# A change to a kernel

A Trainium2 kernel in Tile for eight cores. Each change is traced through the code before it is run; then its result is given, and at the end why.

## The inputs

From the reference program:

~~~python
kernel_name = 'mk_xattn_seq_d2_seqx_r8_f164f6'
~~~

The reference program's inputs, by name, type and shape, before any split over the cores:

~~~text
x: bfloat16 [8, 256, 160]
ctx_768: bfloat16 [8, 512, 96]
L0_xattn_n1_g: bfloat16 [160]
L0_xattn_n1_b: bfloat16 [160]
L0_xattn_q1: bfloat16 [160, 160]
L0_xattn_k1: bfloat16 [160, 160]
L0_xattn_v1: bfloat16 [160, 160]
L0_xattn_o1_w: bfloat16 [160, 160]
L0_xattn_o1_b: bfloat16 [160]
L0_xattn_n2_g: bfloat16 [160]
L0_xattn_n2_b: bfloat16 [160]
L0_xattn_q2: bfloat16 [160, 160]
L0_xattn_k2: bfloat16 [96, 160]
L0_xattn_v2: bfloat16 [96, 160]
L0_xattn_o2_w: bfloat16 [160, 160]
L0_xattn_o2_b: bfloat16 [160]
L0_xattn_n3_g: bfloat16 [160]
L0_xattn_n3_b: bfloat16 [160]
L0_xattn_ff_w1: bfloat16 [160, 1280]
L0_xattn_ff_b1: bfloat16 [1280]
L0_xattn_ff_w2: bfloat16 [640, 160]
L0_xattn_ff_b2: bfloat16 [160]
L1_xattn_Wq: bfloat16 [160, 160]
L1_xattn_Wk: bfloat16 [96, 160]
L1_xattn_Wv: bfloat16 [96, 160]
L1_xattn_Wq_ca: bfloat16 [4, 160]
L1_xattn_Wk_ca: bfloat16 [96, 160]
L1_xattn_Wv_ca: bfloat16 [96, 160]
L1_xattn_Wout: bfloat16 [160, 160]
L1_xattn_b_out: bfloat16 [160]
~~~

## The kernel

This version passes the check below.

~~~python
from concourse import mybir
import concourse.bass as bass
BF = mybir.dt.bfloat16
F32 = mybir.dt.float32
I32 = mybir.dt.int32
ACTF = mybir.ActivationFunctionType
ALU = mybir.AluOpType
AX = mybir.AxisListType
ET = mybir.EngineType
def input_shard_spec():
    b = ("core_a", "core_b", "hbm")
    return {"x": (b, None, None), "ctx_768": (b, None, None)}
def kernel(tc, ins, outs):
    nc = tc.nc
    out = outs[0]
    L0 = lambda n: ins["L0_xattn_" + n]
    L1 = lambda n: ins["L1_xattn_" + n]
    S8 = 8.0 ** -0.5
    S20 = 20.0 ** -0.5
    G = nc.gpsimd
    V = nc.vector
    A = nc.scalar
    with (
        tc.tile_pool(name="sb", bufs=1) as sb,
        tc.tile_pool(name="pp", bufs=4) as pp,
        tc.psum_pool(name="ps", bufs=1) as psp,
    ):
        def T(name, shape, dt=BF):
            return sb.tile(shape, dt, name=name)
        cnt = [0, 0]
        def PB(bank, shape, dt=F32):
            cnt[0] += 1
            return psp.tile(shape, dt, name="b%d_%d" % (bank, cnt[0]), offset=2048 * bank)
        def MS(shape, dt=F32):
            return PB(7, shape, dt)
        def AV(shape=(128, 512), dt=F32):
            return PB(6, list(shape), dt)
        def SC():
            cnt[1] ^= 1
            return PB(3 - 3 * cnt[1], [128, 3, 512])
        def mm(o, l, r, start=True, stop=True, **kw):
            nc.tensor.matmul(o, l, r, start=start, stop=stop, **kw)
        with tc.manual_schedule(engines={ET.PE, ET.DVE, ET.Activation, ET.Pool}):
            def wload(name, src, bias=None):
                t = T(name, [81 if bias is not None else 80, 2, src.shape[1]])
                SP.dma_start(out=t[0:80], in_=src.rearrange("(k p) n -> p k n", p=80))
                if bias is not None:
                    SP.dma_start(out=t[80:81, 1, :], in_=bias.rearrange("(o n) -> o n", o=1))
                return t
            def gbload(n):
                t = T(n + "gb_b", [80, 2, 2])
                with nc.allow_non_contiguous_dma(reason="tiny"):
                    SP.dma_start(out=t[:, 0, :], in_=L0(n + "_g").rearrange("(k p) -> p k", p=80))
                    SP.dma_start(out=t[:, 1, :], in_=L0(n + "_b").rearrange("(k p) -> p k", p=80))
                return t, T(n + "gb", [80, 2, 2], F32)
            def load(name, src):
                t = T(name, list(src.shape))
                SP.dma_start(out=t[:], in_=src[:, :])
                return t
            SP = nc.sync
            x = T("x", [128, 2, 160])
            SP.dma_start(out=x[:], in_=ins["x"][0].rearrange("(p h) d -> p h d", h=2))
            ctx = T("ctx", [128, 4, 96])
            A.dma_start(out=ctx[:], in_=ins["ctx_768"][0].rearrange("(p t) d -> p t d", t=4))
            k2 = T("k2", [96, 160])
            A.dma_start(out=k2[:], in_=L0("k2")[:, :])
            q1 = wload("q1", L0("q1"))
            gb1b, gb1 = gbload("n1")
            k1 = wload("k1", L0("k1"))
            v1 = wload("v1", L0("v1"))
            v2 = load("v2", L0("v2"))
            o1 = wload("o1", L0("o1_w"), L0("o1_b"))
            gb2b, gb2 = gbload("n2")
            q2 = wload("q2", L0("q2"))
            wk = load("wk", L1("Wk"))
            wv = load("wv", L1("Wv"))
            wq = wload("wq", L1("Wq"))
            ca = T("ca", [4, 96])
            SP.dma_start(out=ca[:], in_=ins["ctx_768"][0, 508:512, :])
            wqca = load("wqca", L1("Wq_ca"))
            wkca = load("wkca", L1("Wk_ca"))
            wvca = load("wvca", L1("Wv_ca"))
            wo = wload("wo", L1("Wout"), L1("b_out"))
            o2 = wload("o2", L0("o2_w"), L0("o2_b"))
            gb3b, gb3 = gbload("n3")
            w1 = wload("w1", L0("ff_w1"), L0("ff_b1"))
            w2 = T("w2", [128, 5, 160])
            SP.dma_start(out=w2[:], in_=L0("ff_w2").rearrange("(k p) n -> p k n", p=128))
            b2z = T("b2z", [81, 160])
            nhalf = T("nhalf", [128, 1], F32)
            V.memset(nhalf[:], -0.5)
            warm = T("warm", [128, 1], F32)
            A.activation(warm[:], nhalf[:], ACTF.Exp)
            pid = T("pidx", [128, 1], I32)
            G.iota(pid[:], pattern=[[0, 1]], base=0, channel_multiplier=1)
            lid = T("lidx", [128, 4], I32)
            G.iota(lid[:], pattern=[[1, 4]], base=0, channel_multiplier=0)
            ident = T("ident", [128, 128])
            G.memset(ident[:], 0.0)
            G.affine_select(out=ident[:], in_=ident[:], compare_op=ALU.not_equal, fill=1.0, base=0,
                            pattern=[[-1, 128]], channel_multiplier=1)
            pl = T("plh", [128, 1], I32)
            V.tensor_scalar(pl[:], pid[:], 31, 3, ALU.bitwise_and, ALU.logical_shift_right)
            plf = T("plf", [128, 1], F32)
            V.tensor_copy(plf[:], pl[:])
            mask = T("mask", [128, 4], F32)
            V.tensor_scalar(mask[:], lid[:], plf[:, 0:1], None, ALU.is_equal)
            def ln_stats(xin, n):
                st = T("st" + n, [128, 6], F32)
                mv = T("mv" + n, [128, 2], F32)
                rs = T("rs" + n, [128, 1], F32)
                V.bn_stats(st[:], xin)
                V.bn_aggr(mv[:], st[:])
                V.tensor_scalar(rs[:], mv[:, 1:2], 1e-5, None, ALU.add)
                G.tensor_tensor(rs[:], rs[:], nhalf[:], ALU.pow)
                return mv, rs
            def ln_norm(xin, n, mv, rs):
                xn = T("xn" + n, [128, 160])
                V.tensor_scalar(xn[:], xin, mv[:, 0:1], rs[:, 0:1], ALU.subtract, ALU.mult)
                return xn
            def transp80(src, pt, ident_n=128):
                for k in range(2):
                    nc.tensor.transpose(pt[:, k, :], src[:, 80 * k:80 * k + 80], ident[:ident_n, :ident_n])
            def ln_hT(xn, gb, hT, cols, banks):
                if len(banks) == 1:
                    pt = PB(banks[0], [80, 2, 128], BF)
                    ps = [pt[:, 0, :], pt[:, 1, :]]
                else:
                    ps = [PB(bk, [80, 128], BF)[:] for bk in banks]
                for k in range(2):
                    nc.tensor.transpose(ps[k], xn[:, 80 * k:80 * k + 80], ident[:])
                for k in range(2):
                    if k < len(banks) - 1:
                        A.activation(hT[0:80, k, cols], ps[k], ACTF.Identity, bias=gb[:, 1, k:k + 1], scale=gb[:, 0, k:k + 1])
                    else:
                        V.tensor_scalar(hT[0:80, k, cols], ps[k], gb[:, 0, k:k + 1], gb[:, 1, k:k + 1], ALU.mult, ALU.add)
            reps = {}
            def rep(w, name):
                r = T(name, [80, 2, 4, 32])
                G.tensor_copy(r[:], w[0:80, :, None, 128:160].to_broadcast([80, 2, 4, 32]))
                reps[id(w)] = r
            def wblk(w, k, blk):
                if blk == 0:
                    return w[0:80, k, 0:128]
                return reps[id(w)][:, k].rearrange("p a b -> p (a b)")
            def projT(ps, w, blk, hT, cols):
                for k in range(2):
                    mm(ps, wblk(w, k, blk), hT[0:80, k, cols], start=(k == 0), stop=(k == 1))
            def qmask(ps, dst):
                V.tensor_tensor(dst, ps[:, None, :].to_broadcast([128, 4, 128]),
                                mask[:, :, None].to_broadcast([128, 4, 128]), ALU.mult)
            ctxT = T("ctxT", [96, 512])
            kT2 = T("kT2", [128, 2, 512])
            va2 = T("va2", [128, 4, 20, 9])
            V.memset(va2[:, :, :, 8:9], 1.0)
            va1 = T("va1", [128, 2, 20, 9])
            V.memset(va1[:, :, :, 8:9], 1.0)
            va3 = T("va3", [128, 4, 8, 21])
            V.memset(va3[:, :, :, 20:21], 1.0)
            h1T = T("h1T", [80, 2, 256])
            kT1 = T("kT1", [128, 2, 256])
            qm1 = [T("qm1%d" % hf, [128, 2, 4, 128]) for hf in range(2)]
            h0, h1 = slice(0, 128), slice(128, 256)
            pt = PB(0, [96, 512], BF)
            for t in range(4):
                nc.tensor.transpose(pt[:, 128 * t:128 * t + 128], ctx[:, t, :], ident[:])
            A.copy(ctxT[:], pt[:])
            stats = [ln_stats(x[:, hf, :], "1%d" % hf) for hf in range(2)]
            k2r = T("k2r", [96, 4, 32])
            G.tensor_copy(k2r[:], k2[:, None, 128:160].to_broadcast([96, 4, 32]))
            rep(q1, "q1r")
            rep(k1, "k1r")
            xns = [ln_norm(x[:, hf, :], "1%d" % hf, *stats[hf]) for hf in range(2)]
            V.tensor_copy(gb1[:], gb1b[:])
            ln_hT(xns[0], gb1, h1T, h0, (1, 2))
            pk2 = PB(3, [128, 512])
            mm(pk2[:], k2[:, 0:128], ctxT[:])
            ln_hT(xns[1], gb1, h1T, h1, (4, 5))
            pq0, pk0, pq1 = PB(6, [128, 128]), PB(7, [128, 256]), PB(0, [128, 128])
            projT(pq0[:], q1, 0, h1T, h0)
            projT(pk0[:], k1, 0, h1T, slice(0, 256))
            projT(pq1[:], q1, 1, h1T, h0)
            A.copy(kT2[:, 0, :], pk2[:])
            qmask(pq0[:], qm1[0][:, 0])
            A.copy(kT1[:, 0, :], pk0[:])
            qmask(pq1[:], qm1[0][:, 1])
            cnt[1] = 1
            def front():
                ps = MS([128, 256])
                projT(ps[:], k1, 1, h1T, slice(0, 256))
                V.tensor_copy(kT1[:, 1, :], ps[:])
                ps = AV([128, 320])
                for jt in range(2):
                    for k in range(2):
                        mm(ps[:, 160 * jt:160 * jt + 160], h1T[:, k, 128 * jt:128 * jt + 128], v1[0:80, k, :], start=(k == 0), stop=(k == 1))
                V.tensor_copy(va1[:, :, :, 0:8], ps[:].rearrange("p (t h d) -> p t h d", t=2, d=8))
            def rest1():
                for blk in range(2):
                    ps = MS([128, 128])
                    projT(ps[:], q1, blk, h1T, h1)
                    qmask(ps[:], qm1[1][:, blk])
                    yield 1
                ps = MS([128, 512])
                mm(ps[:], k2r[:].rearrange("p a b -> p (a b)"), ctxT[:])
                V.tensor_copy(kT2[:, 1, :], ps[:])
            def values(bank, w, va, d):
                ps = PB(bank, [128, 2, 512])
                for t in range(4):
                    mm(ps[:, t // 2, 160 * (t % 2):160 * (t % 2) + 160], ctxT[:, 128 * t:128 * t + 128], w[:])
                A.copy(va[:, :, :, 0:d].rearrange("p (c t) h d -> p c (t h) d", c=2), ps[:, :, 0:320].rearrange("p c (u d) -> p c u d", d=d))
            class Att:
                def __init__(self, units, smat, avmat, scale, fin, excl=True):
                    self.units, self.smat, self.avmat, self.scale, self.fin = units, smat, avmat, scale, fin
                    self.av, self.first, self.excl = None, True, excl
            tasks = []
            def spawn(gen, at=None, excl=True):
                try:
                    t = [gen, next(gen), at is not None, excl]
                    tasks.insert(len(tasks) if at is None else at, t)
                    return t
                except StopIteration:
                    pass
            def step(t):
                try:
                    t[1] = next(t[0])
                except StopIteration:
                    tasks.remove(t)
            def pull():
                free, ran = True, False
                for i, t in enumerate(list(tasks)):
                    if t[1] > 0:
                        t[1] -= 1
                        if i == 0 and t[1] < 2:
                            free = not t[3]
                    elif free and not ran:
                        step(t)
                        ran = t[3] or not t[2]
            def lazy(gen):
                yield 0
                yield from gen
            def finish(t):
                while t in tasks:
                    step(t)
            def finish_all():
                while tasks:
                    step(tasks[0])
            def groups_of(a):
                gs = [a.units[i:i + 3] for i in range(0, len(a.units), 3)]
                return [Group(a, us, i == len(gs) - 1) for i, us in enumerate(gs)]
            class Group:
                def __init__(self, a, us, last):
                    self.a, self.us, self.last = a, us, last
                def scores(self):
                    self.sc = SC()
                    for s, u in enumerate(self.us):
                        self.a.smat(u, self.sc[:, s, :])
                def consume(self):
                    self.p = pp.tile([128, 3, 512], BF, name="p")
                    m = len(self.us)
                    A.activation(self.p[:, 0:m, :], self.sc[:, 0:m, :], ACTF.Exp, scale=self.a.scale)
                def post(self):
                    a = self.a
                    if a.av is None:
                        a.av = AV([128, 512], F32)
                    for s, u in enumerate(self.us):
                        a.avmat(u, self.p[:, s, :], a)
                    if self.last:
                        spawn(a.fin(a.av), sum(t[2] for t in tasks), a.excl)
            def stream(items, pre=None, hooks={}):
                n = len(items)
                for it in items[0:2]:
                    it.scores()
                if pre:
                    pre()
                for g, it in enumerate(items):
                    it.consume()
                    last = getattr(it, "last", False)
                    if last:
                        it.post()
                    if g + 2 < n:
                        items[g + 2].scores()
                    if not last and not (g + 1 < n and getattr(items[g + 1], "last", False)):
                        pull()
                    if not last:
                        it.post()
                    if g < n - 1 and not (getattr(items[g + 1], "last", False)):
                        pull()
                    if g in hooks:
                        hooks[g]()
            def attn8(qm, kT, va, njt, fin, excl=True):
                units = []
                for kk in range(njt):
                    units += [(rg, kk, rg, 0) for rg in range(4)]
                units += [(4, jt, jt % 4, 1) for jt in range(njt)]
                def smat(u, o):
                    g, jt, rg, blk = u
                    r = slice(32 * rg, 32 * rg + 32)
                    mm(o, kT[r, blk, 128 * jt:128 * jt + 128], qm[r, blk, :, :].rearrange("p a b -> p (a b)"))
                def avmat(u, p, a):
                    g, jt, rg, blk = u
                    for lh in range(4):
                        h = 4 * g + lh
                        mm(a.av[:, 9 * h:9 * h + 9], p[:, 128 * lh:128 * lh + 128], va[:, jt, h, :],
                           start=a.first, stop=True, skip_group_check=True)
                        a.first = False
                return Att(units, smat, avmat, S8, fin, excl)
            RL = T("RL", [128, 104], F32)
            G.memset(RL[:], 1.0)
            rcol = {"10": 0, "11": 20, "20": 40, "21": 60, "30": 80, "ca": 88, "31": 96}
            def norm(av, H, d, n, P=128):
                a3 = av[:P, 0:H * (d + 1)].rearrange("p (h e) -> p h e", e=d + 1)
                rl = RL[:P, rcol[n]:rcol[n] + H]
                V.reciprocal(rl, a3[:, :, d])
                o = T("on" + n, [P, H, d])
                V.tensor_tensor(o[:], a3[:, :, 0:d], rl[:, :, None].to_broadcast([P, H, d]), ALU.mult)
                return o[:].rearrange("p h e -> p (h e)")
            rep(q2, "q2r")
            G.memset(b2z[:], 0.0)
            SP.dma_start(out=b2z[80:81, :], in_=L0("ff_b2").rearrange("(o n) -> o n", o=1))
            def gap20(w, name, rows):
                g = T(name, [rows, 8, 32])
                G.memset(g[:], 0.0)
                G.tensor_copy(g[:, :, 0:20], w[:].rearrange("p (h d) -> p h d", d=20))
                return g[:].rearrange("p h e -> p (h e)")
            kT3 = T("kT3", [128, 2, 512])
            wkg = gap20(wk, "wkg", 96)
            sel = T("sel", [80, 4, 32])
            G.memset(sel[:], 0.0)
            G.affine_select(out=sel[:], in_=sel[:], compare_op=ALU.not_equal, fill=1.0, base=0,
                            pattern=[[-20, 4], [-1, 32]], channel_multiplier=1)
            G.memset(sel[:, :, 20:32], 0.0)
            E = T("E", [96, 2, 128])
            G.memset(E[:], 1.0)
            G.affine_select(out=E[:], in_=E[:], compare_op=ALU.is_ge, fill=0.0, base=0,
                            pattern=[[95, 2], [190, 128]], channel_multiplier=-255)
            G.affine_select(out=E[:], in_=E[:], compare_op=ALU.is_ge, fill=0.0, base=254,
                            pattern=[[-95, 2], [-190, 128]], channel_multiplier=255)
            hmask = T("hmask", [80, 2, 8])
            G.memset(hmask[:], 1.0)
            G.affine_select(out=hmask[:], in_=hmask[:], compare_op=ALU.is_ge, fill=0.0, base=0,
                            pattern=[[80, 2], [-20, 8]], channel_multiplier=1)
            G.affine_select(out=hmask[:], in_=hmask[:], compare_op=ALU.is_ge, fill=0.0, base=19,
                            pattern=[[-80, 2], [20, 8]], channel_multiplier=-1)
            wqg = T("wqg", [128, 2, 8, 32])
            G.memset(wqg[:], 0.0)
            xg = T("xg", [128, 2, 8, 32])
            G.memset(xg[:], 0.0)
            G.memset(xg[:, :, :, 20:21], 1.0)
            qcn = T("qcn", [96, 8, 32])
            qcT = T("qcT", [128, 2, 96])
            wqT = T("wqT", [80, 2, 160])
            kb = T("kb", [80, 2, 8, 4])
            vb = T("vb", [80, 2, 8, 4])
            Mt = T("Mt", [80, 2, 32])
            Nt = T("Nt", [32, 160])
            wqcag = gap20(wqca, "wqcag", 4)
            caT = ctxT[:].rearrange("p (t j) -> p t j", j=128)[:, :, 127]
            oTs = {}
            for n in ("10", "11", "20", "21", "30", "31"):
                oTs[n] = T("oT" + n, [81, 2, 128])
                G.memset(oTs[n][64:81, 1, :], 1.0)
            def otrans(o, n):
                pt = MS([80, 2, 128], BF)
                transp80(o, pt)
                V.tensor_copy(oTs[n][0:80], pt[:])
                return oTs[n]
            def oproj(oT, w, res, xo, bank=7):
                ps = PB(bank, [128, 160])
                mm(ps[:], oT[0:80, 0, :], w[0:80, 0, :], True, False)
                mm(ps[:], oT[0:81, 1, :], w[0:81, 1, :], False, True)
                V.tensor_tensor(xo, ps[:], res, ALU.add)
            def chain(av, n, w, res, xo, gb, gbb, hT, banks, lazily=False):
                if lazily:
                    yield 0
                o = norm(av, 20, 8, n)
                yield 0
                oT = otrans(o, n)
                yield 0
                oproj(oT, w, res, xo)
                mv, rs = ln_stats(xo, n + "n")
                if gbb is not None:
                    V.tensor_copy(gb[:], gbb[:])
                yield 3
                xn = ln_norm(xo, n + "n", mv, rs)
                ln_hT(xn, gb, hT, slice(0, 128), banks)
                yield 0
            x1 = [T("x1%d" % h, [128, 160], F32) for h in range(2)]
            x2 = [T("x2%d" % h, [128, 160], F32) for h in range(2)]
            x3 = [T("x3%d" % h, [128, 160], F32) for h in range(2)]
            h2T = [T("h2T%d" % h, [80, 2, 128]) for h in range(2)]
            qm2 = [T("qm2%d" % h, [128, 2, 4, 128]) for h in range(2)]
            h3T = [T("h3T%d" % h, [81, 2, 128]) for h in range(2)]
            for h in range(2):
                G.memset(h3T[h][64:81, 1, :], 1.0)
            chain1_ready = []
            def chain1(hf):
                def f(av):
                    yield from chain(av, "1%d" % hf, o1, x[:, hf, :], x1[hf][:], gb2, gb2b if hf == 0 else None, h2T[hf], ((7, 2), (7,))[hf], hf == 1)
                    for blk in range(2):
                        ps = MS([128, 128])
                        projT(ps[:], q2, blk, h2T[hf], slice(0, 128))
                        qmask(ps[:], qm2[hf][:, blk])
                        if blk == 0:
                            chain1_ready.append(hf)
                            yield 1
                return f
            def chain2(hf):
                def f(av):
                    yield from chain(av, "2%d" % hf, o2, x1[hf][:], x2[hf][:], gb3, gb3b if hf == 0 else None, h3T[hf], ((7,), (7, 5))[hf])
                return f
            spawn_rest = lambda: (front(), spawn(lazy(rest1())))
            stream([g for hf in range(2) for g in groups_of(attn8(qm1[hf], kT1, va1, 2, chain1(hf)))], pre=spawn_rest)
            cA, cB = [t for t in tasks if t[2]]
            for t in [t for t in tasks if not t[2]]:
                finish(t)
            lo = 3 * cnt[1]
            pks = [PB(lo + 2 * b, [128, 512]) for b in range(2)]
            mm(pks[0][:], wkg[:, 0:128], ctxT[:])
            step(cA)
            A.copy(kT3[:, 0, :], pks[0][:])
            values(3 - lo, wv, va3, 20)
            step(cA)
            mm(pks[1][:], wkg[:, 128:256], ctxT[:])
            A.copy(kT3[:, 1, :], pks[1][:])
            values(lo, v2, va2, 8)
            step(cB)
            cnt[1] ^= 1
            def prepare():
                ps = MS([128, 320])
                for blk in range(2):
                    mm(ps[:, 160 * blk:160 * blk + 160], sel[:].rearrange("p a b -> p (a b)"), wq[:, blk, :])
                V.tensor_copy(wqg[:, :, :, 0:20], ps[:].rearrange("p (b h d) -> p b h d", b=2, d=20))
                yield 0
                ps = MS([96, 256])
                mm(ps[:], ca[:], wqcag)
                V.tensor_scalar(qcn[:].rearrange("p h e -> p (h e)"), ps[:], S20, None, ALU.mult)
                yield 0
                both = MS([80, 512])
                pt = both[:, 0:160].bitcast(BF).rearrange("p (a n) -> p a n", a=2)
                ps = both[:, 160:176].rearrange("p (i k t) -> p i k t", i=2, k=2)
                for a in range(2):
                    for b in range(2):
                        nc.tensor.transpose(pt[:, a, 80 * b:80 * b + 80], wq[:, b, 80 * a:80 * a + 80], ident[:80, :80])
                for i, w in enumerate((wkca, wvca)):
                    for k in range(2):
                        mm(ps[:, i, k, :], w[:, 80 * k:80 * k + 80], caT)
                V.tensor_copy(wqT[:], pt)
                for i, dst in enumerate((kb, vb)):
                    V.tensor_tensor(dst[:], ps[:, i, :, None, :].to_broadcast([80, 2, 8, 4]),
                                    hmask[:, :, :, None].to_broadcast([80, 2, 8, 4]), ALU.mult)
            def token_weights(bank):
                pt, pm, pn = PB(bank, [128, 2, 96], BF), PB(bank + 1, [80, 2, 32]), PB(bank + 2, [32, 160])
                for blk in range(2):
                    nc.tensor.transpose(pt[:, blk, :], qcn[:, 4 * blk:4 * blk + 4, :].rearrange("p h e -> p (h e)"), ident[:96, :96])
                for b in range(2):
                    for a in range(2):
                        mm(pm[:, b, :], wqT[:, a, 80 * b:80 * b + 80], kb[:, a, :, :].rearrange("p h t -> p (h t)"), start=(a == 0), stop=(a == 1))
                for a in range(2):
                    mm(pn[:], vb[:, a, :, :].rearrange("p h t -> p (h t)"), wo[0:80, a, :], start=(a == 0), stop=(a == 1))
                def leave():
                    A.copy(Nt[:], pn[:])
                    A.copy(qcT[:], pt[:])
                    A.activation(Mt[:], pm[:], ACTF.Copy, scale=S20)
                return leave
            class FF1:
                def __init__(self, hf, bank):
                    self.hf, self.g, self.a = hf, PB(bank, [128, 2, 512]), PB(bank + 2, [128, 512])
                    self.ge, self.ff, self.f4 = T("ge%d" % hf, [128, 640]), T("ff%d" % hf, [128, 512]), T("f4%d" % hf, [128, 128])
                def mms(self, lo, hi):
                    gf = self.g[:].rearrange("p a b -> p (a b)")
                    for i in range(lo, hi):
                        f = (5, 6, 7, 8, 9, 4, 0, 1, 2, 3)[i]
                        d = gf[:, 128 * i:128 * i + 128] if i < 6 else self.a[:, 128 * (i - 6):128 * (i - 6) + 128]
                        h = h3T[self.hf]
                        mm(d, w1[0:80, 0, 128 * f:128 * f + 128], h[0:80, 0, :], True, False)
                        mm(d, w1[0:81, 1, 128 * f:128 * f + 128], h[0:81, 1, :], False, True)
                def gelu(self):
                    A.activation(self.ge[:], self.g[:].rearrange("p a b -> p (a b)")[:, 0:640], ACTF.Gelu)
                def mult(self):
                    V.tensor_tensor(self.ff[:], self.a[:], self.ge[:, 0:512], ALU.mult)
                def mult_pool(self):
                    av = T("av%d" % self.hf, [128, 512])
                    A.copy(av[:], self.a[:])
                    G.tensor_tensor(self.ff[:], av[:], self.ge[:, 0:512], ALU.mult)
                def mult2(self):
                    V.tensor_tensor(self.f4[:], self.g[:, 1, 128:256], self.ge[:, 512:640], ALU.mult)
            xgT = T("xgT", [128, 2, 256])
            qT3 = T("qT3", [128, 2, 256])
            mnx = [T("mnx%d" % h, [96, 2, 4], F32) for h in range(2)]
            def ff2(fm):
                hf = fm.hf
                ps = AV([128, 160], F32)
                mm(ps[:], h3T[hf][0:81, 1, :], b2z[:], True, False)
                for f in range(4):
                    mm(ps[:], fm.ff[:, 128 * f:128 * f + 128], w2[:, f, :], start=False, stop=False)
                yield
                mm(ps[:], fm.f4[:], w2[:, 4, :], start=False, stop=True)
                V.tensor_tensor(xg[:, hf, :, 0:20], ps[:].rearrange("p (h d) -> p h d", d=20),
                                x2[hf][:].rearrange("p (h d) -> p h d", d=20), ALU.add)
                yield
                V.tensor_tensor(x3[hf][:], ps[:], x2[hf][:], ALU.add)
                yield
            def xtrans(hf, bank=7):
                cols = slice(128 * hf, 128 * hf + 128)
                pt = PB(bank, [128, 2, 128], BF)
                for blk in range(2):
                    nc.tensor.transpose(pt[:, blk, :], xg[:, hf, 4 * blk:4 * blk + 4, :].rearrange("p h e -> p (h e)"), ident[:])
                (A.copy if hf == 0 else V.tensor_copy)(xgT[:, :, cols], pt[:])
            def qproj3(hf, copy):
                cols = slice(128 * hf, 128 * hf + 128)
                ps = MS([128, 2, 128])
                for cb in range(2):
                    for rb in range(2):
                        mm(ps[:, cb, :], wqg[:, rb, 4 * cb:4 * cb + 4, :].rearrange("p h e -> p (h e)"), xgT[:, rb, cols],
                           start=(rb == 0), stop=(rb == 1))
                copy(qT3[:, :, cols], ps[:])
            def ca_scores(hf, banks):
                cols = slice(128 * hf, 128 * hf + 128)
                ps = [PB(b, [96, 2, 128]) for b in banks]
                for blk in range(2):
                    for lh in range(4):
                        r = slice(32 * lh, 32 * lh + 32)
                        mm(ps[lh][:, blk, :], qcT[r, blk, :], xgT[r, blk, cols])
                return [lambda lh=lh: V.tensor_reduce(mnx[hf][:, :, lh], ps[lh][:], AX.X, ALU.max, negate=True) for lh in range(4)]
            fA = []
            def early_ff():
                fA.append(FF1(0, 3 - 3 * (1 - cnt[1])))
                fA[0].mms(0, 2)
            spawn(lazy(prepare()))
            stream([g for hf in range(2) for g in groups_of(attn8(qm2[hf], kT2, va2, 4, chain2(hf)))], hooks={12: early_ff})
            for t in [t for t in tasks if not t[2]]:
                finish(t)
            cB = tasks[0]
            fA = fA[0]
            lo = 3 - 3 * (1 - cnt[1])
            hi = 3 - lo
            fA.mms(2, 5)
            step(cB)
            fA.mms(5, 6)
            fA.gelu()
            fA.mms(6, 8)
            step(cB)
            fA.mms(8, 10)
            fA.mult_pool()
            token_weights(hi)()
            fA2 = ff2(fA)
            next(fA2)
            finish(cB)
            fA.mult2()
            next(fA2)
            fB = FF1(1, hi)
            fB.mms(0, 4)
            xtrans(0, lo)
            fB.mms(4, 6)
            fB.gelu()
            A.activation(warm[:], nhalf[:], ACTF.Exp)
            m0 = ca_scores(0, (lo, lo + 1, lo + 2, 7))
            fB.mms(6, 10)
            next(fA2)
            for f in m0[:2]:
                f()
            fB.mult()
            fB.mult2()
            for f in m0[2:]:
                f()
            qproj3(0, V.tensor_copy)
            p2T = T("p2T", [32, 256])
            mine = [T("mine%d" % h, [128, 160]) for h in range(2)]
            qcm = T("qcm", [128, 2, 96])
            class G3:
                def __init__(self, hf, heads, bank):
                    self.hf, self.heads = hf, heads
                    cols = slice(128 * hf, 128 * hf + 128)
                    self.sc = PB(bank, [128, 3, 512])
                    for s, h in enumerate(heads):
                        r = slice(32 * (h % 4), 32 * (h % 4) + 32)
                        for jt in range(4):
                            mm(self.sc[:, s, 128 * jt:128 * jt + 128], kT3[r, h // 4, 128 * jt:128 * jt + 128], qT3[r, h // 4, cols])
                def exp(self):
                    m = len(self.heads)
                    self.p = pp.tile([128, 3, 512], BF, name="p")
                    A.activation(self.p[:, 0:m, :], self.sc[:, 0:m, :], ACTF.Exp, scale=S20)
                def av(self, av):
                    for s, h in enumerate(self.heads):
                        for jt in range(4):
                            mm(av[:, 21 * h:21 * h + 21], self.p[0:127, s, 128 * jt:128 * jt + 128], va3[0:127, jt, h, :],
                               start=(h == 0 and jt == 0), stop=True, skip_group_check=True)
            def ca_query():
                V.tensor_copy(qcn[:, :, 20:21], mnx[0][:].rearrange("p b l -> p (b l)")[:, :, None])
                pt = MS([128, 2, 96], BF)
                for blk in range(2):
                    nc.tensor.transpose(pt[:, blk, :], qcn[:, 4 * blk:4 * blk + 4, :].rearrange("p h e -> p (h e)"), ident[:96, :96])
                V.tensor_copy(qcm[:], pt[:])
            class CA:
                def __init__(self, jt, bank):
                    self.jt = jt
                    self.s3, self.sm = PB(7, [128, 192]), PB(bank, [128, 3, 512])
                    for blk in range(2):
                        for lh in (3, 0, 1, 2):
                            r = slice(32 * lh, 32 * lh + 32)
                            d = self.s3[:, 96 * blk:96 * blk + 96] if lh == 3 else self.sm[:, lh, 96 * blk:96 * blk + 96]
                            mm(d, xgT[r, blk, 128 * jt:128 * jt + 128], qcm[r, blk, :])
                def exp(self):
                    self.p = T("p3%d" % self.jt, [128, 4, 192])
                    A.activation(self.p[:, 3, :], self.s3[:], ACTF.Exp)
                    A.activation(self.p[:, 0:3, :], self.sm[:, :, 0:192], ACTF.Exp)
                def av(self, av):
                    for h in range(8):
                        c = 96 * (h // 4)
                        mm(av[0:96, 21 * h:21 * h + 21], self.p[:, h % 4, c:c + 96], xg[:, self.jt, h, 0:21],
                           start=(self.jt == 0 and h == 0), stop=True, skip_group_check=True)
            fB2 = ff2(fB)
            next(fB2)
            next(fB2)
            a0 = G3(0, (0, 1, 2), lo)
            a0.exp()
            xtrans(1)
            a1 = G3(0, (3, 4, 5), hi)
            a1.exp()
            qproj3(1, V.tensor_copy)
            ca_query()
            next(fB2)
            s0 = CA(0, lo)
            s0.exp()
            avA = AV()
            a0.av(avA)
            s1 = CA(1, hi)
            s1.exp()
            a1.av(avA)
            a2 = G3(0, (6, 7), lo)
            a2.exp()
            cav = MS([96, 512])
            s0.av(cav)
            s1.av(cav)
            c1 = norm(cav, 8, 20, "ca", 96)
            b0 = G3(1, (0, 1, 2), hi)
            b0.exp()
            pt = MS([80, 2, 96], BF)
            transp80(c1, pt, 96)
            c1T = T("c1T", [80, 2, 96])
            V.tensor_copy(c1T[:], pt[:])
            a2.av(avA)
            p2s = MS([96, 8, 4])
            for k in range(2):
                mm(p2s[:].rearrange("p h t -> p (h t)"), c1T[:, k, :], Mt[:, k, :], start=(k == 0), stop=(k == 1))
            mx = T("mx", [96, 8], F32)
            V.tensor_reduce(mx[:], p2s[:], AX.X, ALU.max)
            sd = T("sd", [96, 8, 4], F32)
            V.tensor_tensor(sd[:], p2s[:], mx[:, :, None].to_broadcast([96, 8, 4]), ALU.subtract)
            o = norm(avA, 8, 20, "30")
            pe = T("pe", [96, 8, 4], F32)
            A.activation(pe[:], sd[:], ACTF.Exp)
            b1 = G3(1, (3, 4, 5), lo)
            b1.exp()
            pt = MS([80, 2, 128], BF)
            transp80(o, pt)
            avB = AV()
            b0.av(avB)
            sme = T("sme", [96, 8], F32)
            V.tensor_reduce(sme[:], pe[:], AX.X, ALU.add)
            rsm = T("rsm", [96, 8], F32)
            V.reciprocal(rsm[:], sme[:])
            p2 = T("p2", [96, 8, 4])
            V.tensor_tensor(p2[:], pe[:], rsm[:, :, None].to_broadcast([96, 8, 4]), ALU.mult)
            oT = oTs["30"]
            V.tensor_copy(oT[0:80], pt[:])
            b2 = G3(1, (6, 7), hi)
            b2.exp()
            pq = MS([32, 256])
            mm(pq[:], p2[:].rearrange("p h t -> p (h t)"), E[:].rearrange("p h j -> p (h j)"))
            V.tensor_copy(p2T[:], pq[:])
            b1.av(avB)
            pa, po = PB(lo, [128, 160]), PB(lo + 1, [128, 160])
            mm(pa[:], oT[0:80, 0, :], wo[0:80, 0, :], True, False)
            mm(pa[:], oT[0:81, 1, :], wo[0:81, 1, :], False, False)
            mm(pa[:], p2T[:, 0:128], Nt[:], False, True)
            V.tensor_tensor(mine[0][:], pa[:], x3[0][:], ALU.add)
            b2.av(avB)
            o = norm(avB, 8, 20, "31")
            pt = MS([80, 2, 128], BF)
            transp80(o, pt)
            oT = oTs["31"]
            V.tensor_copy(oT[0:80], pt[:])
            mm(po[:], p2T[:, 128:256], Nt[:], True, False)
            mm(po[:], oT[0:80, 0, :], wo[0:80, 0, :], False, False)
            mm(po[:], oT[0:81, 1, :], wo[0:81, 1, :], False, True)
            V.tensor_tensor(mine[1][:], po[:], x3[1][:], ALU.add)
        every = [T("every%d" % h, [128, 8, 160]) for h in range(2)]
        with tc.collective(replica_groups=[list(range(8))], shared_outs=[e[:] for e in every], sems=2) as cc:
            incs = [cc.remote_dma_broadcast_einops(every[h][:], mine[h][:], remote_sem=cc.sems[h],
                                                   repeat="R p f -> S p R f") for h in range(2)]
            for h in range(2):
                cc.wait_inc(cc.sems[h], incs[h], acquire=[every[h][:]])
                nc.sync.dma_start(out=out[:, :, :].rearrange("r (p h) d -> h p r d", h=2)[h], in_=every[h][:])
~~~

## The check

Each version is built for the chip and then run in the instruction-level simulator with its race detector on. The run must end, and the outputs must be finite and agree with the reference within bounds. A version can fail by a data race, a semaphore race, a deadlock, NaN or inf, wrong values, a read of memory that it has not written, or a refusal by the build. The simulator fills memory that was never written with NaN and refuses most reads of bytes that still belong to an earlier tile. Tile gives a tile its slot at its first write; tiles of one tag take their slots in the order in which the code first writes them, while other ready work may be reordered; a deadlock over slots is found when the kernel is built.

## Change 1, to the kernel above

~~~diff
--- before.py
+++ after.py
@@ -382,6 +382,8 @@
                     V.tensor_copy(gb[:], gbb[:])
                 yield 3
                 xn = ln_norm(xo, n + "n", mv, rs)
+                if n == "21":
+                    yield 0
                 ln_hT(xn, gb, hT, slice(0, 128), banks)
                 yield 0
             x1 = [T("x1%d" % h, [128, 160], F32) for h in range(2)]
@@ -478,15 +480,11 @@
                     A.activation(self.ge[:], self.g[:].rearrange("p a b -> p (a b)")[:, 0:640], ACTF.Gelu)
                 def mult(self):
                     V.tensor_tensor(self.ff[:], self.a[:], self.ge[:, 0:512], ALU.mult)
-                def mult_pool(self):
-                    av = T("av%d" % self.hf, [128, 512])
-                    A.copy(av[:], self.a[:])
-                    G.tensor_tensor(self.ff[:], av[:], self.ge[:, 0:512], ALU.mult)
                 def mult2(self):
                     V.tensor_tensor(self.f4[:], self.g[:, 1, 128:256], self.ge[:, 512:640], ALU.mult)
             xgT = T("xgT", [128, 2, 256])
             qT3 = T("qT3", [128, 2, 256])
-            mnx = [T("mnx%d" % h, [96, 2, 4], F32) for h in range(2)]
+            mnx = T("mnx", [96, 2, 4])
             def ff2(fm):
                 hf = fm.hf
                 ps = AV([128, 160], F32)
@@ -514,14 +512,14 @@
                         mm(ps[:, cb, :], wqg[:, rb, 4 * cb:4 * cb + 4, :].rearrange("p h e -> p (h e)"), xgT[:, rb, cols],
                            start=(rb == 0), stop=(rb == 1))
                 copy(qT3[:, :, cols], ps[:])
-            def ca_scores(hf, banks):
-                cols = slice(128 * hf, 128 * hf + 128)
-                ps = [PB(b, [96, 2, 128]) for b in banks]
+            def ca_scores(bank):
+                pm, p3 = PB(bank, [96, 3, 2, 256]), AV([96, 2, 128])
                 for blk in range(2):
                     for lh in range(4):
                         r = slice(32 * lh, 32 * lh + 32)
-                        mm(ps[lh][:, blk, :], qcT[r, blk, :], xgT[r, blk, cols])
-                return [lambda lh=lh: V.tensor_reduce(mnx[hf][:, :, lh], ps[lh][:], AX.X, ALU.max, negate=True) for lh in range(4)]
+                        mm(p3[:, blk, :] if lh == 3 else pm[:, lh, blk, 0:128], qcT[r, blk, :], xgT[r, blk, 0:128])
+                V.tensor_reduce(mnx[:, :, 3], p3[:], AX.X, ALU.max, negate=True)
+                V.tensor_reduce(mnx[:, :, 0:3].rearrange("p b l -> p l b"), pm[:, :, :, 0:128], AX.X, ALU.max, negate=True)
             fA = []
             def early_ff():
                 fA.append(FF1(0, 3 - 3 * (1 - cnt[1])))
@@ -541,12 +539,13 @@
             fA.mms(6, 8)
             step(cB)
             fA.mms(8, 10)
-            fA.mult_pool()
+            fA.mult()
             token_weights(hi)()
             fA2 = ff2(fA)
             next(fA2)
+            step(cB)
+            fA.mult2()
             finish(cB)
-            fA.mult2()
             next(fA2)
             fB = FF1(1, hi)
             fB.mms(0, 4)
@@ -554,16 +553,9 @@
             fB.mms(4, 6)
             fB.gelu()
             A.activation(warm[:], nhalf[:], ACTF.Exp)
-            m0 = ca_scores(0, (lo, lo + 1, lo + 2, 7))
+            m0 = ca_scores(lo)
+            qproj3(0, V.tensor_copy)
             fB.mms(6, 10)
-            next(fA2)
-            for f in m0[:2]:
-                f()
-            fB.mult()
-            fB.mult2()
-            for f in m0[2:]:
-                f()
-            qproj3(0, V.tensor_copy)
             p2T = T("p2T", [32, 256])
             mine = [T("mine%d" % h, [128, 160]) for h in range(2)]
             qcm = T("qcm", [128, 2, 96])
@@ -586,7 +578,7 @@
                             mm(av[:, 21 * h:21 * h + 21], self.p[0:127, s, 128 * jt:128 * jt + 128], va3[0:127, jt, h, :],
                                start=(h == 0 and jt == 0), stop=True, skip_group_check=True)
             def ca_query():
-                V.tensor_copy(qcn[:, :, 20:21], mnx[0][:].rearrange("p b l -> p (b l)")[:, :, None])
+                V.tensor_copy(qcn[:, :, 20:21], mnx[:].rearrange("p b l -> p (b l)")[:, :, None])
                 pt = MS([128, 2, 96], BF)
                 for blk in range(2):
                     nc.tensor.transpose(pt[:, blk, :], qcn[:, 4 * blk:4 * blk + 4, :].rearrange("p h e -> p (h e)"), ident[:96, :96])
@@ -609,19 +601,22 @@
                         c = 96 * (h // 4)
                         mm(av[0:96, 21 * h:21 * h + 21], self.p[:, h % 4, c:c + 96], xg[:, self.jt, h, 0:21],
                            start=(self.jt == 0 and h == 0), stop=True, skip_group_check=True)
+            a0 = G3(0, (0, 1, 2), lo)
+            a0.exp()
+            fB.mult()
+            fB.mult2()
+            a1 = G3(0, (3, 4, 5), hi)
+            a1.exp()
+            ca_query()
+            next(fA2)
             fB2 = ff2(fB)
             next(fB2)
             next(fB2)
-            a0 = G3(0, (0, 1, 2), lo)
-            a0.exp()
-            xtrans(1)
-            a1 = G3(0, (3, 4, 5), hi)
-            a1.exp()
-            qproj3(1, V.tensor_copy)
-            ca_query()
-            next(fB2)
             s0 = CA(0, lo)
             s0.exp()
+            xtrans(1, 7)
+            qproj3(1, V.tensor_copy)
+            next(fB2)
             avA = AV()
             a0.av(avA)
             s1 = CA(1, hi)
~~~

### Trace

1. Hunks in order.
 - `chain`: for `n == "21"` an extra `yield 0` between `ln_norm` and `ln_hT`.
 - `mult_pool` and its SBUF tile `av%d` are removed.
 - `mnx`: two fp32 `[96,2,4]` tiles become one bf16 tile.
 - `ca_scores(bank)`: four tiles in banks `lo, lo+1, lo+2, 7` become `pm` `[96,3,2,256]` at `bank` and `p3 = AV([96, 2, 128])` in bank 6; the reductions are now issued inside the function.
 - Tail A: `fA.mult()` replaces `fA.mult_pool()`; a `step(cB)` is added; `fA.mult2()` is issued before `finish(cB)`.
 - Tail B: `ca_scores(lo)`, `qproj3(0)`, `fB.mms(6, 10)`; the third `next(fA2)`, `fB.mult()` and `fB.mult2()` leave this place.
 - `ca_query` reads `mnx[:]`.
 - Tail C: `a0`, `fB.mult`, `fB.mult2`, `a1`, `ca_query`, `next(fA2)`, `fB2` with two `next`, `s0`, `xtrans(1, 7)`, `qproj3(1)`, `next(fB2)`.

2. Bank numbers. `cnt[1] = 1` precedes the first stream. `attn8` with `njt=2` has 8+2=10 units, 4 groups per half, 8 toggles, so 1 again. `cnt[1] ^= 1` gives 0. The second stream has 16+4=20 units, 7 groups per half, 14 toggles, so 0. Then `lo = 3 - 3 * (1 - 0) = 0` and `hi = 3`. `fA` holds banks 0 to 2, and `token_weights(hi)` and `fB` hold 3 to 5.

3. The extra yield. `spawn` runs `norm`. The first `step(cB)` runs `otrans`, the second `oproj` and the statistics, ending at `yield 3`. The added `step(cB)` runs `ln_norm` and stops. `finish(cB)` runs `ln_hT` in banks 7 and 5. Bank 5 last held `pn`, which `A.copy(Nt[:], pn[:])` has read by then. `h3T[1]` is written before `fB.mms(0, 4)` reads it. This closes.

4. `fA.mult()`: V reads `self.a` in bank 2 and `ge`, and writes the bf16 `ff`. One operand is in PSUM, the other in SBUF, which is legal. `ff2` reads `ff` only afterwards. `fA.mult2()` reads `g[:, 1, 128:256]` in bank 1 before `xtrans(0, lo)` and `ca_scores(lo)` take banks 0 to 2. The step 4 accesses are in order.

5. Shapes in `ca_scores`. One `lh` slot of `pm` is 2 × 256 × 4 = 2048 bytes, one bank; three slots fill banks 0 to 2. Each matmul writes 96 partitions × 128 columns, inside a bank. The reduction input `[96,3,2,128]` gives `[96,3,2]`, matching `mnx[:, :, 0:3].rearrange("p b l -> p l b")`. The `p3` reduction gives `[96,2]`. All eight `mnx` columns per partition are written before `ca_query` reads them. A maximum rounded to bf16 equals the earlier fp32 value copied into bf16 `qcn`, so values do not change. Whether a bf16 output of a max trips a builder check is not shown by these lines; a max accumulates nothing.

6. Bank 6. Question: is the previous occupant finished when `p3` is first written? `ff2(fA)` opens `ps = AV([128, 160], F32)` in bank 6: bytes 0 to 639 on partitions 0 to 127. Its first `next` issues five matmuls. Its second `next` issues the last matmul and the add into `xg[:, 0]`. Its third `next` is `V.tensor_tensor(x3[hf][:], ps[:], x2[hf][:], ALU.add)`, another read of `ps`.
 In the earlier version `ca_scores` used banks 0, 1, 2, 7, so bank 6 stayed with `ps` until that third `next`, and only then `ff2(fB)` opened a new `AV`.
 In the changed version the order is: second `next(fA2)`, `xtrans(0, lo)`, `ca_scores(lo)` writing `p3` in bank 6 (1024 bytes on partitions 0 to 95), `qproj3(0)`, `fB.mms(6, 10)`, `a0`, `a1`, `ca_query()`, and only then the third `next(fA2)`. The two tiles overlap in bytes 0 to 639 of partitions 0 to 95, and `ps` still has a reader to come. The suspicion does not close.

7. What that does to the schedule. `p3` is a separate tile at the same offset, so its first write, the matmul with `qcT[r, blk, :]` at `lh == 3`, needs the bytes of `ps` released. Release of a tile depends on all its accessors, among them the late V add into `x3[0]`. V is in `manual_schedule`, so it keeps the written order, and the Trainium skill's PSUM page states that VectorE's queue is strict FIFO. On V the order is the `p3` reduction, the `pm` reduction, the `qproj3(0)` copy, `fB.mult`, `fB.mult2`, the `ca_query` copies, then the `x3[0]` add.
 So the PE matmul into `p3` waits for the `x3[0]` add. The add stands behind `V.tensor_reduce(mnx[:, :, 3], p3[:], ...)`, and that waits for the same matmul. The cycle is closed, on every schedule that keeps the written order. If instead the slot were handed over without that wait, the `x3[0]` add would read bank 6 after `p3` had replaced the sums.

8. Remaining places. `a0` takes banks 0 to 2 after both reductions; `fB.mult` and `fB.mult2` read banks 5 and 4 before `a1` takes 3 to 5. `CA(0, lo)` reads `xgT` columns 0 to 127 and `qcm`, both written earlier. `s0.exp()` reads bank 7 before `xtrans(1, 7)` claims it. `xg[:, 1]` is written by the second `next(fB2)` before `xtrans(1, 7)`. `qproj3(1)` fills `qT3` before `b0`. `x3[1]` is read from `fB2`'s tile before `avA = AV()` is first written. These close.

9. Weighing. One fault stands: `p3` claims bank 6 while `ps` of `ff2(fA)` has a later reader on the same engine that must first read `p3`. It is met at slot assignment, before values exist, so a deadlock found by the build is the expected form; a refused read of another tile's bytes is the alternative, with wrong values behind it. The forecast is a deadlock.

Verdict before the run: it deadlocks (chance of passing: 4 in 100).

### Result

The version deadlocked.

~~~text
concourse.bass_interp.DeadlockException: Deadlock detected!
Tile b6_76_941 (needed by I-945, InstMatmult from kernel.py::42) is waiting for a slot of tag 'offset=12288 bytes=2048 bufs=1 align_bytes=32' of pool 'ps' (bufs=1); all of that tag's slots are held by b6_69_900.
If the tiles on a line above must be live at the same time, raise bufs= for their tag or give some of them another tag.
If tiles on the same bytes must be live at the same time, give one of them other bytes, for example with offset= or a larger ring window.
Core 0, ins I-946, InstMatmult from kernel.py::42 deadlocked waiting for instruction I-945, InstMatmult from kernel.py::42 to start in instruction I-946
Core 0, ins I-947, InstMatmult from kernel.py::42 deadlocked waiting for instruction I-946, InstMatmult from kernel.py::42 to start in instruction I-947
Core 0, ins I-950, InstTensorReduce from kernel.py::521 deadlocked waiting for instruction I-945, InstMatmult from kernel.py::42 to complete in instruction I-950
Core 0, ins I-950, InstTensorReduce from kernel.py::521 deadlocked waiting for instruction I-949, InstMatmult from kernel.py::42 to complete in instruction I-950
Core 0, ins I-951, InstTensorReduce from kernel.py::522 deadlocked waiting for instruction I-946, InstMatmult from kernel.py::42 to complete in instruction I-951
Core 0, ins I-951, InstTensorReduce from kernel.py::522 deadlocked waiting for instruction I-947, InstMatmult from concourse/kern
~~~

## Trying a fix

Step 7 found it. `b6_76_941` is `p3`, `b6_69_900` is `ps` of `ff2(fA)`, and offset 12288 is bank 6. I-945 is the first `p3` matmul and I-950 its reduction. `p3` needs a free bank; bank 7 keeps the late `x3[0]` add.

~~~diff
--- before.py
+++ after.py
@@ -514,5 +514,5 @@
                 copy(qT3[:, :, cols], ps[:])
             def ca_scores(bank):
-                pm, p3 = PB(bank, [96, 3, 2, 256]), AV([96, 2, 128])
+                pm, p3 = PB(bank, [96, 3, 2, 256]), MS([96, 2, 128])
                 for blk in range(2):
                     for lh in range(4):
~~~

Bank 7 was last used by `ln_hT` in `finish(cB)`, whose reader precedes the new matmuls. `qproj3(0)` takes it next, and its copy stands behind the `p3` reduction on V, so no cycle forms. Bank 6 keeps `ps` until the third `next(fA2)`, before `ff2(fB)` writes there. The space total is unchanged. The remaining risk is a fault that the deadlock hid in the reordered tail; recounting banks 0 to 7 there shows none. Chance of passing: 90 in 100.

The patched version passed the check.

The run confirms that `p3` in bank 7 breaks the cycle and that nothing behind the deadlock fails the check; the patched version was not run on a chip. The patch cures the fault. It gives up the move of `p3` to bank 6, and the `qproj3(0)` matmuls now wait for the `p3` reduction, since both use bank 7. Issuing the third `next(fA2)` before `ca_scores(lo)` is another place to mend.

## Why change 1 failed

The message shows that the tag has `bufs=1` and that the tile `ps` of `ff2(fA)` holds its slot. A new tile in those bytes needs the old one released, and release waits for every access, a late one included. `manual_schedule` lists VectorE, so the scheduler cannot move the late add forward. The earlier kernel was protected because its `ca_scores` used banks `lo`, `lo + 1`, `lo + 2` and 7, and no new tile took bank 6 before `ps` had its last reader.

On a chip. The build stops while the instructions are being ordered, so no program exists and nothing reaches a chip.

The trace in hindsight. The forecast was right, and its deciding steps, 6 and 7, hold. The result settles the alternative left in steps 7 and 9, a slot handed over without a wait: the slot was kept. Step 5's doubt about a builder check on a bf16 maximum is settled by the patched version, which keeps the bf16 `mnx` and passes. Recounted: 8 and 14 toggles leave `lo` at 0 and `hi` at 3, as step 2 has it.

To carry over. When a change moves a tile into bytes with one slot, find the last access to the previous tile there, here a read inside a generator resumed later. Check that nothing which that access must wait for, through its data or through the order of its engine, waits in turn for the first write of the new tile.
